# Last batch's bias add moved from ScalarE to VectorE with its statistics pulled earlier, and the ghost-row matmul moved forward inside the stencil accumulation

A Trainium2 kernel in raw Bass, reviewed for correctness before it was run.

## The reference

~~~python
import numpy as np
import jax
import jax.numpy as jnp
def _softmax(x, axis=-1):
    return jax.nn.softmax(x, axis=axis)
def _gelu(x):
    return jax.nn.gelu(x, approximate=True)
def _silu(x):
    return jax.nn.silu(x)
def _sigmoid(x):
    return jax.nn.sigmoid(x)
def _layernorm(x, axis=-1, eps=1e-05):
    m = jnp.mean(x, axis=axis, keepdims=True)
    v = jnp.var(x, axis=axis, keepdims=True)
    return (x - m) / jnp.sqrt(v + eps)
def _scatter_add(tgt, idx, src, axis=0):
    return tgt.at[idx].add(src)
def _segment_sum(src, seg, n):
    return jax.ops.segment_sum(src, seg, n)
kernel_name = 'mk_cond_seq_d2_seqx_r2_afaad2'
def setup_inputs(seed: int=0):
    np.random.seed(seed)
    _w = jnp.asarray
    def _rec_inputs():
        import jax
        import jax.numpy as jnp
        _rk = jax.random.key(seed)
        x = 0.4999 + 0.2886 * jax.random.normal(jax.random.fold_in(_rk, 1), (32, 512, 512), jnp.float32)
        _lenS = 512 - jax.random.randint(jax.random.fold_in(_rk, 7), (32,), 0, max(1, 512 // 4) + 1, jnp.int32)
        _lenS2 = 512 - jax.random.randint(jax.random.fold_in(_rk, 8), (32,), 0, max(1, 512 // 4) + 1, jnp.int32)
        condB_dt = jax.random.uniform(jax.random.fold_in(_rk, 11), (32,), jnp.float32, 0.0, 0.981965)
        itok_B_0_15 = jax.random.randint(jax.random.fold_in(_rk, 12), (32,), 0, 16, jnp.int32)
        return (x, condB_dt, itok_B_0_15)
    x, condB_dt, itok_B_0_15 = _rec_inputs()
    def _L0_cond_setup():
        import jax, jax.numpy as jnp
        import numpy as np
        B, NX, NY = (16, 512, 512)
        def _grad(f, axis):
            fm = jnp.moveaxis(f, axis, -1)
            g = (jnp.roll(fm, -1, -1) - jnp.roll(fm, 1, -1)) * 0.5
            g0 = (-3.0 * fm[..., 0] + 4.0 * fm[..., 1] - fm[..., 2]) * 0.5
            gN = (3.0 * fm[..., -1] - 4.0 * fm[..., -2] + fm[..., -3]) * 0.5
            g = g.at[..., 0].set(g0).at[..., -1].set(gN)
            return jnp.moveaxis(g, -1, axis)
        def _grad2(f, axis):
            fm = jnp.moveaxis(f, axis, -1)
            g = jnp.roll(fm, -1, -1) - 2.0 * fm + jnp.roll(fm, 1, -1)
            g0 = 2.0 * fm[..., 0] - 5.0 * fm[..., 1] + 4.0 * fm[..., 2] - fm[..., 3]
            gN = 2.0 * fm[..., -1] - 5.0 * fm[..., -2] + 4.0 * fm[..., -3] - fm[..., -4]
            g = g.at[..., 0].set(g0).at[..., -1].set(gN)
            return jnp.moveaxis(g, -1, axis)
        key = jax.random.key(seed)
        k1, k2, k3, k4 = jax.random.split(key, 4)
        f = jax.random.uniform(k1, (B, NX, NY), dtype=jnp.float32)
        A_grid = jax.random.normal(k2, (2, NX, NY), dtype=jnp.float32)
        B_grid = jax.random.uniform(k3, (3, NX, NY), dtype=jnp.float32)
        dt = jax.random.uniform(k4, (B,), dtype=jnp.float32)
        return {'f': f, 'A_grid': A_grid, 'B_grid': B_grid, 'dt': dt}
    _L0_cond_all = _L0_cond_setup()
    _L0_cond_in = {k: v for k, v in _L0_cond_all.items() if k in ('A_grid', 'B_grid')}
    del _L0_cond_all
    def _L1_cond_setup():
        import jax, jax.numpy as jnp
        import numpy as np
        B, S, D = (32, 512, 512)
        A = 128
        E = 16
        LN_EPS = 1e-05
        key = jax.random.key(seed)
        ks = jax.random.split(key, 10)
        s = lambda fan_in: 1.0 / np.sqrt(fan_in)
        return {'hidden_states': jax.random.normal(ks[0], (B, S, D), dtype=jnp.float32), 'domain_id': jax.random.randint(ks[1], (B,), 0, E, dtype=jnp.int64), 'down_W': jax.random.uniform(ks[2], (A, D), jnp.float32, -s(D), s(D)), 'down_b': jax.random.uniform(ks[3], (A,), jnp.float32, -s(D), s(D)), 'up_W': jax.random.uniform(ks[4], (D, A), jnp.float32, -s(A), s(A)), 'up_b': jax.random.uniform(ks[5], (D,), jnp.float32, -s(A), s(A)), 'expert_W': jax.random.uniform(ks[6], (E, A, A), jnp.float32, -s(A), s(A)), 'expert_b': jax.random.uniform(ks[7], (E, A), jnp.float32, -s(A), s(A)), 'domain_emb': jax.random.normal(ks[8], (E, A), dtype=jnp.float32), 'ln_gamma': jnp.ones((D,), jnp.float32), 'ln_beta': jnp.zeros((D,), jnp.float32)}
    _L1_cond_all = _L1_cond_setup()
    _L1_cond_in = {k: v for k, v in _L1_cond_all.items() if k in ('down_W', 'down_b', 'up_W', 'up_b', 'expert_W', 'expert_b', 'domain_emb', 'ln_gamma', 'ln_beta')}
    del _L1_cond_all
    return {'x': x, 'condB_dt': condB_dt, 'itok_B_0_15': itok_B_0_15, 'L0_cond_A_grid': _L0_cond_in['A_grid'], 'L0_cond_B_grid': _L0_cond_in['B_grid'], 'L1_cond_down_W': _L1_cond_in['down_W'], 'L1_cond_down_b': _L1_cond_in['down_b'], 'L1_cond_up_W': _L1_cond_in['up_W'], 'L1_cond_up_b': _L1_cond_in['up_b'], 'L1_cond_expert_W': _L1_cond_in['expert_W'], 'L1_cond_expert_b': _L1_cond_in['expert_b'], 'L1_cond_domain_emb': _L1_cond_in['domain_emb'], 'L1_cond_ln_gamma': _L1_cond_in['ln_gamma'], 'L1_cond_ln_beta': _L1_cond_in['ln_beta']}
def reference(x, condB_dt, itok_B_0_15, L0_cond_A_grid, L0_cond_B_grid, L1_cond_down_W, L1_cond_down_b, L1_cond_up_W, L1_cond_up_b, L1_cond_expert_W, L1_cond_expert_b, L1_cond_domain_emb, L1_cond_ln_gamma, L1_cond_ln_beta):
    import jax
    import jax.numpy as jnp
    def _L0_cond_ref(f, A_grid, B_grid, dt):
        import jax, jax.numpy as jnp
        import numpy as np
        B, NX, NY = (16, 512, 512)
        def _grad(f, axis):
            fm = jnp.moveaxis(f, axis, -1)
            g = (jnp.roll(fm, -1, -1) - jnp.roll(fm, 1, -1)) * 0.5
            g0 = (-3.0 * fm[..., 0] + 4.0 * fm[..., 1] - fm[..., 2]) * 0.5
            gN = (3.0 * fm[..., -1] - 4.0 * fm[..., -2] + fm[..., -3]) * 0.5
            g = g.at[..., 0].set(g0).at[..., -1].set(gN)
            return jnp.moveaxis(g, -1, axis)
        def _grad2(f, axis):
            fm = jnp.moveaxis(f, axis, -1)
            g = jnp.roll(fm, -1, -1) - 2.0 * fm + jnp.roll(fm, 1, -1)
            g0 = 2.0 * fm[..., 0] - 5.0 * fm[..., 1] + 4.0 * fm[..., 2] - fm[..., 3]
            gN = 2.0 * fm[..., -1] - 5.0 * fm[..., -2] + 4.0 * fm[..., -3] - fm[..., -4]
            g = g.at[..., 0].set(g0).at[..., -1].set(gN)
            return jnp.moveaxis(g, -1, axis)
        Af = A_grid[None] * f[:, None]
        Bf = B_grid[None] * f[:, None]
        gradv_Af = _grad(Af[:, 0], 1) + _grad(Af[:, 1], 2)
        gradvv_Bf = _grad2(Bf[:, 0], 1) + _grad2(Bf[:, 1], 2) + _grad(_grad(Bf[:, 2], 2), 1) + _grad(_grad(Bf[:, 2], 1), 2)
        df = -gradv_Af + gradvv_Bf * 0.5
        f_new = f + df * dt[:, None, None]
        return jnp.maximum(f_new, 0.0)
    def _L1_cond_ref(hidden_states, domain_id, down_W, down_b, up_W, up_b, expert_W, expert_b, domain_emb, ln_gamma, ln_beta):
        import jax, jax.numpy as jnp
        import numpy as np
        B, S, D = (32, 512, 512)
        A = 128
        E = 16
        LN_EPS = 1e-05
        residual = hidden_states
        hidden = jnp.einsum('bsd,ad->bsa', hidden_states, down_W) + down_b
        hidden = jax.nn.gelu(hidden, approximate=False)
        valid = (domain_id >= 0) & (domain_id < E)
        idx = jnp.clip(domain_id, 0, E - 1)
        Wsel = expert_W[idx]
        bsel = expert_b[idx]
        expert_out = jnp.einsum('bsa,boa->bso', hidden, Wsel) + bsel[:, None, :]
        domain_output = jnp.where(valid[:, None, None], expert_out, hidden)
        hidden = domain_output + domain_emb[idx][:, None, :]
        hidden = jnp.einsum('bsa,da->bsd', hidden, up_W) + up_b
        x = hidden + residual
        mu = jnp.mean(x, axis=-1, keepdims=True)
        var = jnp.mean(jnp.square(x - mu), axis=-1, keepdims=True)
        return (x - mu) * jax.lax.rsqrt(var + LN_EPS) * ln_gamma + ln_beta
    x = _L0_cond_ref(x, L0_cond_A_grid, L0_cond_B_grid, condB_dt)
    x = _L1_cond_ref(x, itok_B_0_15, L1_cond_down_W, L1_cond_down_b, L1_cond_up_W, L1_cond_up_b, L1_cond_expert_W, L1_cond_expert_b, L1_cond_domain_emb, L1_cond_ln_gamma, L1_cond_ln_beta)
    return x
_drawn_inputs = setup_inputs
def setup_inputs(seed=0):
    import zlib
    import numpy as np
    out = dict(_drawn_inputs(seed))
    spreads = {'L1_cond_ln_gamma': (1.0, 0.2), 'L1_cond_ln_beta': (0.0, 0.1)}
    factors = {'L1_cond_down_b': 8.0}
    for name, (base, spread) in spreads.items():
        noise = np.random.default_rng([zlib.crc32(name.encode()), seed]).standard_normal(out[name].shape)
        drawn = base * np.exp(spread * noise) if base else spread * noise
        out[name] = jnp.asarray(drawn.astype(out[name].dtype))
    for name, factor in factors.items():
        out[name] = (out[name] * factor).astype(out[name].dtype)
    return out
~~~

## The kernel before

This version passed the check below.

~~~python
import concourse.bass as bass
from concourse import mybir
from contextlib import ExitStack
def stencil_adapter_kernel(nc, x, dt_b, expert_id, A_grid, B_grid, down_W, down_b, up_W, up_b,
                           expert_W, expert_b, domain_emb, ln_gamma, ln_beta, out):
    fp32, i32 = mybir.dt.float32, mybir.dt.int32
    ALU, ACT, AX = mybir.AluOpType, mybir.ActivationFunctionType, mybir.AxisListType
    NB, S, DD = x.shape
    A, E = down_b.shape[0], expert_b.shape[0]
    P = 128
    T = S // P
    CB = DD // P
    H = DD // 2
    R = 4
    EDGE_OPS = 20
    LEAD = 4
    EPS = 1e-5
    KEEP0, KEEPN, ROWS = E, E + 1, E + 2
    V_UPB, V_DOWNB = ROWS, ROWS + CB
    GRAD = (3.0, -3.0, 1.0, 0.0)
    GRAD2 = (4.0, -6.0, 4.0, -1.0)
    EDGE = (-3.0, 4.0, -1.0)
    x_v = x.rearrange("b (p t) d -> b p (t d)", t=T)
    out_v = out.rearrange("b (p t) d -> b p (t d)", t=T)
    grid_v = [g.rearrange("c (p t) d -> c p t d", t=T) for g in (A_grid, B_grid)]
    comb_dram = nc.dram_tensor("comb_dram", [ROWS, P, DD + CB], fp32, kind="Internal").ap()
    ctx = ExitStack()
    with ctx:
        def sb(name, shape, dt=fp32):
            return ctx.enter_context(nc.sbuf_tensor(name, shape, dt))
        def pb(name, shape):
            return ctx.enter_context(nc.psum_tensor(name, shape, fp32))
        def sem(name):
            return ctx.enter_context(nc.semaphore(name))
        c_xp, c_xm, c_yp, c_ym, c_c, c_z = (sb(n, [P, T, DD]) for n in ("c_xp", "c_xm", "c_yp", "c_ym", "c_c", "c_z"))
        c_yghost = sb("c_yghost", [P, 2, T, 4])
        c_dedge = sb("c_dedge", [P, 2, T, 3])
        wide = sb("wide", [P, P + 4])
        ident, shift_up, shift_down = wide[:, 2:P + 2], wide[:, 3:P + 3], wide[:, 1:P + 1]
        dts = sb("dts", [P, 2])
        gamma, beta = sb("gamma", [P, DD]), sb("beta", [P, DD])
        downT = sb("downT", [P, CB, A])
        upT = sb("upT", [A, DD])
        vecT = sb("vecT", [P, P])
        biasT = sb("biasT", [P, CB, ROWS])
        rows = sb("rows", [1, NB], i32)
        ghosts = sb("ghosts", [P, DD])
        picks = sb("picks", [P, 2 * NB])
        minus_half, one_over_d, eps = (sb(n, [P, 2]) for n in ("minus_half", "one_over_d", "eps"))
        f = sb("f", [P, 2, T, DD])
        u = sb("u", [P, 2, T, DD])
        one = sb("one", [P, 1])
        U, V, Yp, Ym, C = (sb(n, [P, 2, T, H]) for n in ("U", "V", "Yp", "Ym", "C"))
        Z = sb("Z", [P, T, DD])
        D = sb("D", [P, 2, T, H])
        W = sb("W", [P, T, H])
        yg_part = sb("yg_part", [P, 2, T, 4])
        de_part = sb("de_part", [P, 2, T, 3])
        xT = sb("xT", [P, CB, S])
        xbT = sb("xbT", [P, CB, S])
        hT = sb("hT", [A, S])
        comb = sb("comb", [P, 2, DD + CB])
        total = sb("total", [P, 4, 2])
        neg_mean = sb("neg_mean", [P, 4, 2])
        squares = sb("squares", [P, 4, 2])
        spent = sb("spent", [P, 2, DD])
        var = sb("var", [P, 4, 2])
        var_eps = sb("var_eps", [P, 4, 2])
        rstd = sb("rstd", [P, 4, 2])
        g = sb("g", [P, 4, 2, DD])
        rf, rb2 = xT[:, 2:4, :], xbT[:, 2:4, :]
        ra0, rb0 = xT[:, 0:2, :], xbT[:, 0:2, :]
        far_f, far_b2 = spent[0:2 * NB, 0, :], spent[0:2 * NB, 1, :]
        w_far = sb("w_far", [2 * NB, 1])
        w_grad, w_grad2, w_z = (sb(n, [P, 2]) for n in ("w_grad", "w_grad2", "w_z"))
        dt2 = sb("dt2", [P, 1])
        halfX, halfY = g[:, 0:2, :, :], g[:, 2:4, :, :]
        flat = lambda v: v.rearrange("p a b d -> p (a b d)")
        downN = U[:, 0, :, :].rearrange("p t h -> p (t h)")[:, 0:DD]
        upN = U[:, 1, :, :].rearrange("p t h -> p (t h)")[:, 0:DD]
        vec_a = V[:, 0, 0, 0:P]
        vec_b = V[:, 1, 0, 0:P]
        expert = halfX.rearrange("p n j d -> p (n j d)").rearrange("p (e a) -> p e a", e=E)
        staged = sb("staged", [P, R, DD + CB])
        idx_i = sb("idx_i", [1, NB], i32)
        idx_w = sb("idx_w", [1, 4, NB])
        x_ps = [pb(f"x_ps{n}", [P, S]) for n in range(2)]
        u_ps = pb("u_ps", [P, T, H])
        y_ps = [pb(f"y_ps{n}", [P, DD]) for n in range(T)]
        names = ("ends_zeroed w_ready c_done expert_in small_in ids_in border_in vecs_in zeroed seeded wide_ready down_in up_in "
                 "half_ready sum_ready c_ready z_ready coef_ready edge_ready weights_t weights_ready vec_sum vec_t vec_ready bias_ps bias_ready "
                 "comb_ps_ready comb_sb_ready border_step ghosts_ready idx_step rows_ready "
                 "picks_ready u_ready u_ps_ready z_done d_done xp_done edge_parts edges_done xm_done uv_done y_done "
                 "x_ready x_taken xb_ready h_ready hid_ready y_ready total_done mean_done squares_done g_done var_done ve_done rstd_ready out_ready")
        s = {n: sem(n) for n in names.split()}
        grid_in = {n: sem(f"grid_in_{n}") for n in ("A0", "B0", "A1", "B1", "B2")}
        f_in = [sem(f"f_in{k}") for k in range(2)]
        comb_in = [sem(f"comb_in{k}") for k in range(2)]
        comb_stored = [sem(f"comb_stored{k}") for k in range(R)]
        stored = [sem(f"stored{n}") for n in range(4)]
        def known(n, least=1):
            return not isinstance(n, int) or n >= least
        def batch_loads(b, k):
            return (b - k) * 16 + 32
        def batch_combs(b, k):
            return (b - k) * 8 + 16
        def all_batches(eng, body):
            for b in range(LEAD):
                body(b, b % 2)
            with eng.Fori(LEAD // 2, NB // 2 - 1) as i:
                body(i * 2, 0)
                body(i * 2 + 1, 1)
            body(NB - 2, 0), body(NB - 1, 1)
        def pair_of(b, k, h, back):
            q = b * 2 + (h - back)
            return (q, (2 * k + h - back) % 4) if known(q, 0) else None
        block = ctx.enter_context(nc.Block())
        @block.sync
        def _(sp):
            sp.dma_start(downN, down_W).then_inc(s["down_in"], 16)
            sp.dma_start(upN.rearrange("p (c a) -> p c a", c=CB), up_W.rearrange("(c p) a -> p c a", p=P)).then_inc(s["up_in"], 16)
            sp.wait_ge(s["zeroed"], 2)
            sp.dma_start(vec_a[0:E, :], expert_b).then_inc(s["vecs_in"], 16)
            sp.dma_start(vec_b[0:E, :], domain_emb).then_inc(s["vecs_in"], 16)
            sp.dma_start(vec_b[KEEP0:KEEP0 + 1, :], domain_emb[0:1, :]).then_inc(s["vecs_in"], 16)
            sp.dma_start(vec_b[KEEPN:KEEPN + 1, :], domain_emb[E - 1:E, :]).then_inc(s["vecs_in"], 16)
            sp.dma_start(vec_b[V_UPB:V_UPB + CB, :], up_b.rearrange("(c p) -> c p", p=P)).then_inc(s["vecs_in"], 16)
            sp.dma_start(vec_b[V_DOWNB:V_DOWNB + 1, :], down_b.rearrange("(a p) -> a p", a=1)).then_inc(s["vecs_in"], 16)
            sp.dma_start(idx_i[:, :], expert_id.rearrange("(a b) -> a b", a=1)).then_inc(s["ids_in"], 16)
            sp.dma_start(c_xp[:, :, :], grid_v[1][0]).then_inc(grid_in["B0"], 16)
            sp.dma_start(c_xm[:, :, :], grid_v[0][0]).then_inc(grid_in["A0"], 16)
            sp.dma_start(c_yp[:, :, :], grid_v[1][1]).then_inc(grid_in["B1"], 16)
            sp.dma_start(c_ym[:, :, :], grid_v[0][1]).then_inc(grid_in["A1"], 16)
            sp.dma_start(f[:, 0, :, :], x_v[0]).then_inc(f_in[0], 16)
            sp.dma_start(dts[:, 0:1], dt_b[0:1].partition_broadcast(P)).then_inc(f_in[0], 16)
            sp.dma_start(c_z[:, :, :], grid_v[1][2]).then_inc(grid_in["B2"], 16)
            sp.wait_ge(s["coef_ready"], 2)
            sp.wait_ge(s["zeroed"], 3)
            sp.dma_start(c_xp[0:1, 0, :], ghosts[0:1, :]).then_inc(s["ends_zeroed"], 16)
            sp.dma_start(c_xm[P - 1:P, T - 1, :], ghosts[0:1, :]).then_inc(s["ends_zeroed"], 16)
            sp.wait_ge(s["sum_ready"], 1)
            sp.dma_start(expert, expert_W.rearrange("e p a -> p e a")).then_inc(s["expert_in"], 16)
            for m in range(2):
                for side in range(2):
                    r0 = 2 * m + (0, S - 4)[side]
                    p0 = 2 * NB * m + NB * side
                    p1 = p0 + NB
                    sp.dma_start(rf[p0:p1, :, :], x[:, r0:r0 + 2, :]).then_inc(s["border_in"], 16)
                    sp.dma_start(dt2[p0:p1, :], dt_b.rearrange("(b a) -> b a", a=1)).then_inc(s["border_in"], 16)
                    for dst, src in ((ra0[p0:p1], A_grid[0]), (rb0[p0:p1], B_grid[0]), (rb2[p0:p1, :, :], B_grid[2])):
                        sp.dma_start(dst, src[r0:r0 + 2, :].partition_broadcast(NB)).then_inc(s["border_in"], 16)
            for side in range(2):
                other, p0 = (S - 1, 0)[side], NB * side
                sp.dma_start(far_f[p0:p0 + NB, :], x[:, other, :]).then_inc(s["border_in"], 16)
                sp.dma_start(far_b2[p0:p0 + NB, :], B_grid[2][other].partition_broadcast(NB)).then_inc(s["border_in"], 16)
            sp.dma_start(f[:, 1, :, :], x_v[1]).then_inc(f_in[1], 16)
            sp.dma_start(dts[:, 1:2], dt_b[1:2].partition_broadcast(P)).then_inc(f_in[1], 16)
            def comb_store(i, k):
                sp.wait_ge(s["comb_sb_ready"], i * R + (k + 1))
                sp.dma_start(comb_dram[i * R + k], staged[:, k, :]).then_inc(comb_stored[k], 16)
            with sp.Fori(1, E // R) as i:
                for k in range(R):
                    comb_store(i - 1, k)
            for k in range(R):
                comb_store(E // R - 1, k)
            for k in range(2):
                comb_store(E // R, k)
            for k in range(R):
                sp.wait_ge(comb_stored[k], 16 * (E // R + (k < 2)))
            sp.wait_ge(s["rows_ready"], 1)
            def table_row(b):
                return sp.value_load(rows[0:1, bass.ds(b, 1)], min_val=0, max_val=ROWS - 1)
            def load_comb(e, k):
                sp.dma_start(comb[:, k, :], comb_dram[bass.ds(e, 1), :, :].rearrange("a p d -> p (a d)")).then_inc(comb_in[k], 16)
            load_comb(table_row(0), 0)
            def store_pair(q, slot):
                b2, th = q
                n = slot
                src = g[:, n, :, :].rearrange("p a d -> p (a d)")
                sp.dma_start(out_v[bass.ds(b2, 1), :, th * 2 * DD:(th + 1) * 2 * DD].rearrange("a p d -> p (a d)"),
                             src).then_inc(stored[n], 16)
            def body(b, k):
                next_row = None if isinstance(b, int) and b == NB - 1 else table_row(b + 1)
                following = b + 2 if isinstance(b, int) else sp.snap(b + 2)
                if known(b, 2):
                    for back, th in ((3, 1), (2, 0)):
                        if known(b, back):
                            sp.wait_ge(s["out_ready"], (b - back) * 2 + (th + 1))
                            store_pair((b - back, th), (2 * (k - back) + th) % 4)
                if not (isinstance(b, int) and b >= NB - 2):
                    sp.wait_ge(s["uv_done"], b * 2 + 2)
                    sp.wait_ge(s["y_done"], b * 2 + 2)
                    sp.dma_start(f[:, k, :, :], x_v[bass.ds(following, 1), :, :].rearrange("a p d -> p (a d)")
                                 ).then_inc(f_in[k], 16)
                    sp.dma_start(dts[:, k:k + 1], dt_b[bass.ds(following, 1)].partition_broadcast(P)).then_inc(f_in[k], 16)
                if next_row is not None:
                    if known(b):
                        sp.wait_ge(s["y_ready"], b * T)
                    load_comb(next_row, 1 - k)
            all_batches(sp, body)
            for q in range(2 * NB - 5, 2 * NB):
                sp.wait_ge(s["out_ready"], q + 1)
                store_pair((q // 2, q % 2), q % 4)
            for n in range(4):
                sp.wait_ge(stored[n], 16 * (NB // 2))
        @block.gpsimd
        def _(pool):
            pool.memset(wide[:, :], 0.0).then_inc(s["seeded"], 1)
            for tile, value in ((minus_half, -0.5), (one_over_d, 1.0 / DD), (eps, EPS), (one, 1.0)):
                pool.memset(tile[:, :], value).then_inc(s["seeded"], 1)
            pool.wait_ge(s["seeded"], 1)
            for n, first in enumerate((2, P + 2, 2 - P)):
                if n:
                    pool.wait_ge(s["wide_ready"], n)
                pool.affine_select(out=wide[:, :], in_=wide[:, :], compare_op=ALU.not_equal, fill=1.0,
                                   base=first, pattern=[[-1, P + 4]], channel_multiplier=1).then_inc(s["wide_ready"], 1)
            pool.wait_ge(s["half_ready"], 2)
            pool.tensor_tensor(out=c_c[:, :, :], in0=halfX.rearrange("p a b d -> p (a b) d"), in1=halfY.rearrange("p a b d -> p (a b) d"),
                               op=ALU.add).then_inc(s["sum_ready"], 1)
            pool.wait_ge(s["coef_ready"], 4)
            def products(b, k, h):
                J = slice(H * h, H * h + H)
                pool.wait_ge(s["u_ready"], b + 1)
                if known(b):
                    pool.wait_ge(s["x_ready"], (b - 1) * CB + (2 * h + 2))
                q = pair_of(b, k, h, 5)
                if q:
                    inverse_deviation(*q)
                e4, e3 = (slice(0, 4), slice(0, 3)) if h == 0 else (slice(DD - 4, DD), slice(DD - 3, DD))
                if known(b):
                    pool.wait_ge(s["edges_done"], (b - 1) * 2 + (h + 1))
                elif h == 0:
                    pool.wait_ge(s["edge_ready"], EDGE_OPS)
                pool.tensor_tensor(out=yg_part[:, h, :, :], in0=u[:, k, :, e4], in1=c_yghost[:, h, :, :], op=ALU.mult)
                pool.tensor_tensor(out=de_part[:, h, :, :], in0=u[:, k, :, e3], in1=c_dedge[:, h, :, :], op=ALU.mult).then_inc(s["edge_parts"], 1)
                a, lo, n = (1, 0, H - 1) if h == 0 else (0, H - 1, H)
                pool.tensor_tensor(out=Ym[:, h, :, a:a + n], in0=u[:, k, :, lo:lo + n], in1=c_ym[:, :, lo:lo + n], op=ALU.mult)
                lo, n = (1, H) if h == 0 else (H + 1, H - 1)
                last = pool.tensor_tensor(out=Yp[:, h, :, 0:n], in0=u[:, k, :, lo:lo + n], in1=c_yp[:, :, lo:lo + n], op=ALU.mult)
                if h == 0:
                    pool.wait_ge(s["w_ready"], b * 2 + 1)
                    last = pool.tensor_tensor(out=C[:, h, :, :], in0=f[:, k, :, J], in1=W[:, :, :], op=ALU.mult)
                last.then_inc(s["y_done"], 1)
            def inverse_deviation(q, n):
                pool.wait_ge(s["squares_done"], q * 2 + 2)
                pool.tensor_tensor(out=var[:, n, :], in0=squares[:, n, :], in1=one_over_d[:, :], op=ALU.mult).then_inc(s["var_done"], 1)
                pool.wait_ge(s["var_done"], q + 1)
                pool.tensor_tensor(out=var_eps[:, n, :], in0=var[:, n, :], in1=eps[:, :], op=ALU.add).then_inc(s["ve_done"], 1)
                pool.wait_ge(s["ve_done"], q + 1)
                pool.tensor_tensor(out=rstd[:, n, :], in0=var_eps[:, n, :], in1=minus_half[:, :], op=ALU.pow).then_inc(s["rstd_ready"], 1)
            def body(b, k):
                for h in range(2):
                    products(b, k, h)
            all_batches(pool, body)
            for q in range(2 * NB - 5, 2 * NB):
                inverse_deviation(q, q % 4)
        @block.scalar
        def _(act):
            act.wait_ge(s["weights_t"], 1)
            act.activation(downT[:, :, :].rearrange("p c a -> p (c a)"), x_ps[0][:, :], ACT.Copy).then_inc(s["weights_ready"], 1)
            act.wait_ge(s["weights_t"], 2)
            act.activation(upT[:, :], x_ps[1][:, :], ACT.Copy).then_inc(s["weights_ready"], 1)
            act.wait_ge(s["vec_t"], 1)
            act.activation(vecT[:, :], y_ps[1][:, 0:P], ACT.Copy).then_inc(s["vec_ready"], 1)
            act.wait_ge(s["vec_ready"], 1)
            act.wait_ge(s["bias_ps"], 1)
            for c in range(CB):
                act.activation(biasT[:, c, :], y_ps[0][:, c * P:c * P + ROWS], ACT.Identity,
                               bias=vecT[:, V_UPB + c:V_UPB + c + 1]).then_inc(s["bias_ready"], 1)
            act.wait_ge(s["bias_ready"], CB)
            act.wait_ge(grid_in["B0"], 16)
            act.activation(flat(halfX), c_xp[:, :, :].rearrange("p t d -> p (t d)"), ACT.Copy, scale=0.5).then_inc(s["half_ready"], 1)
            act.wait_ge(grid_in["B1"], 16)
            act.activation(flat(halfY), c_yp[:, :, :].rearrange("p t d -> p (t d)"), ACT.Copy, scale=0.5).then_inc(s["half_ready"], 1)
            def scale_by_dt(b, k):
                act.wait_ge(f_in[k], batch_loads(b, k))
                if known(b, 2):
                    act.wait_ge(s["uv_done"], (b - 1) * 2)
                    act.wait_ge(s["y_done"], (b - 1) * 2)
                act.activation(u[:, k, :, :].rearrange("p t d -> p (t d)"), f[:, k, :, :].rearrange("p t d -> p (t d)"),
                               ACT.Copy, scale=dts[:, k:k + 1]).then_inc(s["u_ready"], 1)
            def scale_half(b, k, h):
                if known(b) or h:
                    act.wait_ge(s["uv_done"], b * 2 + h)
                act.activation(u_ps[:, :, :], f[:, k, :, H * h:H * h + H], ACT.Copy,
                               scale=dts[:, k:k + 1]).then_inc(s["u_ps_ready"], 1)
            def centre_weights(b, k, h):
                if h:
                    act.wait_ge(s["y_done"], b * 2 + 1)
                elif known(b):
                    act.wait_ge(s["uv_done"], b * 2)
                act.activation(W[:, :, :], c_c[:, :, H * h:H * h + H], ACT.Identity, bias=one[:, :],
                               scale=dts[:, k:k + 1]).then_inc(s["w_ready"], 1)
            scale_by_dt(0, 0)
            scale_half(0, 0, 0)
            act.dma_start(gamma[:, :], ln_gamma.partition_broadcast(P)).then_inc(s["small_in"], 16)
            act.dma_start(beta[:, :], ln_beta.partition_broadcast(P)).then_inc(s["small_in"], 16)
            act.wait_ge(grid_in["B2"], 16)
            act.activation(c_z[:, :, :].rearrange("p t d -> p (t d)"), c_z[:, :, :].rearrange("p t d -> p (t d)"), ACT.Copy, scale=0.25).then_inc(s["z_ready"], 1)
            act.wait_ge(s["sum_ready"], 1)
            act.activation(c_c[:, :, :].rearrange("p t d -> p (t d)"), c_c[:, :, :].rearrange("p t d -> p (t d)"), ACT.Copy, scale=-2.0).then_inc(s["c_ready"], 1)
            act.wait_ge(s["c_ready"], 1)
            act.wait_ge(s["seeded"], 5)
            centre_weights(0, 0, 0)
            def comb_out(i, k, src):
                if known(i):
                    act.wait_ge(comb_stored[k], i * 16)
                act.activation(staged[:, k, DD:DD + CB], biasT[:, :, bass.ds(i * R + k, 1)].rearrange("p c a -> p (c a)"), ACT.Copy)
                act.activation(staged[:, k, 0:DD], src, ACT.Copy).then_inc(s["comb_sb_ready"], 1)
            def comb_row(i, k):
                act.wait_ge(s["comb_ps_ready"], i * R + (k + 1))
                comb_out(i, k, y_ps[k][:, :])
            for k in range(R):
                comb_row(0, k)
            scale_half(0, 0, 1)
            centre_weights(0, 0, 1)
            with act.Fori(1, E // R) as i:
                for k in range(R):
                    comb_row(i, k)
            for k in range(2):
                comb_out(E // R, k, upT[:, :])
            def statistics(q, n):
                if known(q):
                    act.wait_ge(s["squares_done"], q * 2)
                for j in range(2):
                    act.wait_ge(s["y_ready"], q * 2 + (j + 1))
                    act.activation(spent[:, j, :], y_ps[2 * (n % 2) + j][:, :], ACT.Identity,
                                   accum_out=total[:, n, j:j + 1]).then_inc(s["total_done"], 1)
                act.wait_ge(s["total_done"], q * 2 + 2)
                act.activation(neg_mean[:, n, :], total[:, n, :], ACT.Copy, scale=-1.0 / DD).then_inc(s["mean_done"], 1)
                act.wait_ge(s["mean_done"], q + 1)
                for j in range(2):
                    act.activation(spent[:, j, :], y_ps[2 * (n % 2) + j][:, :], ACT.Square, bias=neg_mean[:, n, j:j + 1],
                                   accum_out=squares[:, n, j:j + 1]).then_inc(s["squares_done"], 1)
            def body(b, k):
                last = isinstance(b, int) and b == NB - 1
                if known(b, 2):
                    statistics((b - 2) * 2 + 1, (2 * k + 1) % 4)
                if isinstance(b, int) and b == 0:
                    scale_by_dt(1, 1)
                    scale_half(1, 1, 0)
                    centre_weights(1, 1, 0)
                if known(b):
                    act.wait_ge(s["h_ready"], b + 0)
                    act.wait_ge(s["xb_ready"], b * CB)
                for c in range(CB):
                    act.wait_ge(s["x_ready"], b * CB + (c + 1))
                    if isinstance(b, int) and b == 0 and c == 0:
                        act.wait_ge(s["ghosts_ready"], 1)
                    act.activation(xT[:, c, :], x_ps[(c + k) % 2][:, :], ACT.Relu).then_inc(s["x_taken"], 1)
                    if c == 1 and known(b):
                        if not last:
                            scale_half(b + 1, 1 - k, 0)
                            centre_weights(b + 1, 1 - k, 0)
                        statistics((b - 1) * 2, (2 * (k - 1)) % 4)
                    if c == 2 and not (isinstance(b, int) and b >= NB - 2):
                        scale_by_dt(b + 2, k)
                if not last:
                    scale_half(b + 1, 1 - k, 1)
                    centre_weights(b + 1, 1 - k, 1)
                act.wait_ge(comb_in[k], batch_combs(b, k))
                if known(b):
                    act.wait_ge(s["y_ready"], b * T)
                act.wait_ge(s["x_taken"], b * CB + CB)
                for c in range(CB):
                    act.activation(xbT[:, c, :], xT[:, c, :], ACT.Identity,
                                   bias=comb[:, k, DD + c:DD + c + 1]).then_inc(s["xb_ready"], 1)
                act.wait_ge(s["h_ready"], b + 1)
                act.activation(hT[:, :], x_ps[(CB + k) % 2][:, :], ACT.Gelu, bias=vecT[:, V_DOWNB:V_DOWNB + 1]).then_inc(s["hid_ready"], 1)
            all_batches(act, body)
            for q in range(2 * NB - 3, 2 * NB):
                statistics(q, q % 4)
        @block.tensor
        def _(pe):
            pe.wait_ge(s["wide_ready"], 3)
            pe.wait_ge(s["down_in"], 16)
            for c in range(CB):
                last = pe.transpose(x_ps[0][:, c * P:c * P + P], downN[:, c * P:c * P + P], ident)
            last.then_inc(s["weights_t"], 1)
            pe.wait_ge(s["up_in"], 16)
            for c in range(CB):
                last = pe.transpose(x_ps[1][:, c * P:c * P + P], upN[:, c * P:c * P + P], ident)
            last.then_inc(s["weights_t"], 1)
            pe.wait_ge(s["vec_sum"], 1)
            pe.transpose(y_ps[1][:, 0:P], vec_a, ident).then_inc(s["vec_t"], 1)
            pe.wait_ge(s["weights_ready"], 2)
            pe.wait_ge(s["vec_ready"], 1)
            for c in range(CB):
                last = pe.matmul(y_ps[0][:, c * P:c * P + ROWS], upT[:, c * P:c * P + P], vecT[:, 0:ROWS], start=True, stop=True)
            last.then_inc(s["bias_ps"], 1)
            def comb_row(i, k):
                if isinstance(i, int) and (i, k) == (0, 0):
                    pe.wait_ge(s["expert_in"], 16)
                if known(i):
                    pe.wait_ge(s["comb_sb_ready"], i * R + (k + 1 - R))
                pe.matmul(y_ps[k][:, :], expert[:, i * R + k, :], upT[:, :], start=True, stop=True).then_inc(s["comb_ps_ready"], 1)
            pe.wait_ge(s["bias_ready"], CB)
            for k in range(R):
                comb_row(0, k)
            for i in range(1, E // R):
                for k in range(R):
                    comb_row(i, k)
            def stencil(b, k, h):
                pe.wait_ge(s["y_done"], b * 2 + (h + 1))
                pe.wait_ge(s["uv_done"], b * 2 + (h + 1))
                for c in (2 * h, 2 * h + 1):
                    if c >= 2:
                        pe.wait_ge(s["x_taken"], b * CB + (c - 1))
                    elif known(b):
                        pe.wait_ge(*((s["x_taken"], b * CB), (s["hid_ready"], b + 0))[c])
                    bank, cols, loc = x_ps[(c + k) % 2], slice(c * P, c * P + P), slice((c % 2) * P, (c % 2) * P + P)
                    def add(term, t_out, place=ident, start=False):
                        pe.matmul(bank[:, t_out * P:t_out * P + P], term, place, start=start, stop=False,
                                  is_transpose=True, skip_group_check=True)
                    for t in range(T):
                        add(C[:, h, t, loc], t, start=(t == 0))
                    for t in range(T):
                        add(Yp[:, h, t, loc], t)
                    for t in range(T):
                        add(Ym[:, h, t, loc], t)
                    for t in range(T):
                        add(U[:, h, t, loc], (t - 1) % T, shift_up if t == 0 else ident)
                    if c:
                        for t in range(T):
                            add(D[:, h, t, loc], (t - 1) % T, shift_up if t == 0 else ident)
                    for t in range(T):
                        add(V[:, h, t, loc], (t + 1) % T, shift_down if t == T - 1 else ident)
                    if isinstance(b, int) and b == 0 and c == 0:
                        pe.wait_ge(s["ghosts_ready"], 1)
                    pick = picks[:, :].rearrange("p (s b) -> p b s", b=NB)[:, bass.ds(b, 1), :].rearrange("p a s -> p (a s)")
                    pe.matmul(bank[:, 0:S:S - 1], ghosts[:, cols], pick, start=False, stop=True,
                              skip_group_check=True).then_inc(s["x_ready"], 1)
            def up(b, k, th):
                for t in (2 * th, 2 * th + 1):
                    if t == 0:
                        pe.wait_ge(s["hid_ready"], b + 1)
                        pe.wait_ge(comb_in[k], batch_combs(b, k))
                        pe.wait_ge(s["xb_ready"], b * CB + CB)
                    if known(b) and t == 2 * th:
                        pe.wait_ge(s["out_ready"], (b - 1) * 2 + (th + 1))
                    pe.matmul(y_ps[t][:, :], hT[:, t * P:t * P + P], comb[:, k, 0:DD], start=True, stop=False, skip_group_check=True)
                    for c in range(CB):
                        last = pe.matmul(y_ps[t][:, c * P:c * P + P], xbT[:, c, t * P:t * P + P], ident, start=False,
                                         stop=(c == CB - 1), is_transpose=True, skip_group_check=True)
                    last.then_inc(s["y_ready"], 1)
            def down(b, k):
                pe.wait_ge(s["x_taken"], b * CB + CB)
                for c in range(CB):
                    last = pe.matmul(x_ps[(CB + k) % 2][:, :], downT[:, c, :], xT[:, c, :], start=(c == 0), stop=(c == CB - 1))
                last.then_inc(s["h_ready"], 1)
            def body(b, k):
                for h in range(2):
                    stencil(b, k, h)
                    if known(b):
                        up(b - 1, 1 - k, h)
                down(b, k)
            all_batches(pe, body)
            for th in range(2):
                up(NB - 1, 1, th)
        @block.vector
        def _(dve):
            dve.memset(vec_a, 0.0).then_inc(s["zeroed"], 1)
            dve.memset(vec_b, 0.0).then_inc(s["zeroed"], 1)
            dve.memset(ghosts[:, :], 0.0).then_inc(s["zeroed"], 1)
            for r in range(4):
                p0, col = 2 * NB * (r // 2), slice(r % 2, r % 2 + 1)
                for w, first, last, scale in ((w_grad, GRAD[r], -GRAD[3 - r], 0.5), (w_grad2, GRAD2[r], GRAD2[3 - r], 0.5),
                                              (w_z, GRAD[r], -GRAD[3 - r], 0.25)):
                    dve.memset(w[p0:p0 + NB, col], first * scale)
                    dve.memset(w[p0 + NB:p0 + 2 * NB, col], last * scale).then_inc(s["border_step"], 1)
            dve.memset(w_far[0:NB, :], -0.25)
            dve.memset(w_far[NB:2 * NB, :], 0.25).then_inc(s["border_step"], 1)
            n_border = [13]
            dve.wait_ge(s["wide_ready"], 3)
            dve.tensor_tensor(out=picks[:, :], in0=ident[:, 0:2 * NB], in1=ident[:, 2 * NB:4 * NB], op=ALU.add).then_inc(s["picks_ready"], 1)
            dve.wait_ge(s["ids_in"], 16)
            dve.tensor_scalar(idx_w[:, 0, :], idx_i[:, :], 0.0, float(E - 1), ALU.max, ALU.min).then_inc(s["idx_step"], 1)
            dve.tensor_scalar(idx_w[:, 1, :], idx_i[:, :], 0.0, float(KEEP0), ALU.is_lt, ALU.mult).then_inc(s["idx_step"], 1)
            dve.tensor_scalar(idx_w[:, 2, :], idx_i[:, :], float(E - 1), float(KEEPN - (E - 1)), ALU.is_gt, ALU.mult).then_inc(s["idx_step"], 1)
            dve.wait_ge(s["idx_step"], 3)
            dve.tensor_tensor(out=idx_w[:, 3, :], in0=idx_w[:, 0, :], in1=idx_w[:, 1, :], op=ALU.add).then_inc(s["idx_step"], 1)
            dve.wait_ge(s["idx_step"], 4)
            dve.tensor_tensor(out=rows[:, :], in0=idx_w[:, 3, :], in1=idx_w[:, 2, :], op=ALU.add).then_inc(s["rows_ready"], 1)
            dve.wait_ge(s["vecs_in"], 96)
            dve.tensor_tensor(out=vec_a, in0=vec_a, in1=vec_b, op=ALU.add).then_inc(s["vec_sum"], 1)
            def grids(plus, minus, half, n):
                hv = half.rearrange("p a b d -> p (a b) d")
                dve.wait_ge(s["half_ready"], n + 1)
                dve.scalar_tensor_tensor(out=plus[:, :, :], in0=minus[:, :, :], scalar=-0.5, in1=hv,
                                         op0=ALU.mult, op1=ALU.add).then_inc(s["coef_ready"], 1)
                dve.wait_ge(s["coef_ready"], 1 + 2 * n)
                dve.scalar_tensor_tensor(out=minus[:, :, :], in0=minus[:, :, :], scalar=0.5, in1=hv,
                                         op0=ALU.mult, op1=ALU.add).then_inc(s["coef_ready"], 1)
            dve.wait_ge(grid_in["A0"], 16)
            grids(c_xp, c_xm, halfX, 0)
            dve.wait_ge(grid_in["A1"], 16)
            dve.wait_ge(grid_in["B1"], 16)
            n_edge = 0
            for side in range(2):
                for j in range(4):
                    r = j if side == 0 else 3 - j
                    col = j if side == 0 else DD - 4 + j
                    sign = 1.0 if side == 0 else -1.0
                    w = c_yghost[:, side, :, j]
                    dve.tensor_scalar(w, c_yp[:, :, col], 0.5 * GRAD2[r], None, ALU.mult).then_inc(s["edge_ready"], 1)
                    n_edge += 1
                    if GRAD[r]:
                        dve.wait_ge(s["edge_ready"], n_edge)
                        dve.scalar_tensor_tensor(out=w, in0=c_ym[:, :, col], scalar=0.5 * sign * GRAD[r], in1=w,
                                                 op0=ALU.mult, op1=ALU.add).then_inc(s["edge_ready"], 1)
                        n_edge += 1
            dve.wait_ge(s["edge_ready"], n_edge)
            grids(c_yp, c_ym, halfY, 1)
            dve.wait_ge(s["z_ready"], 1)
            for side in range(2):
                for j in range(3):
                    r = j if side == 0 else 2 - j
                    col = j if side == 0 else DD - 3 + j
                    sign = 1.0 if side == 0 else -1.0
                    dve.tensor_scalar(c_dedge[:, side, :, j], c_z[:, :, col], sign * EDGE[r], None, ALU.mult).then_inc(s["edge_ready"], 1)
                    n_edge += 1
            assert n_edge == EDGE_OPS
            dve.wait_ge(s["edge_ready"], EDGE_OPS)
            dve.wait_ge(s["coef_ready"], 4)
            def row_ghosts():
                def step(ins):
                    ins.then_inc(s["border_step"], 1)
                    n_border[0] += 1
                def settle():
                    dve.wait_ge(s["border_step"], n_border[0])
                dve.wait_ge(s["border_in"], 24 * 16)
                settle()
                step(dve.tensor_scalar(rf[:, :, :], rf[:, :, :], dt2[:, :], None, ALU.mult))
                step(dve.tensor_scalar(far_f, far_f, dt2[0:2 * NB, :], None, ALU.mult))
                settle()
                for r in range(2):
                    step(dve.scalar_tensor_tensor(out=rb2[:, r, :], in0=rb2[:, r, :], scalar=w_z[:, r:r + 1], in1=rf[:, r, :],
                                                  op0=ALU.mult, op1=ALU.mult))
                    step(dve.scalar_tensor_tensor(out=ra0[:, r, :], in0=ra0[:, r, :], scalar=w_grad[:, r:r + 1], in1=rf[:, r, :],
                                                  op0=ALU.mult, op1=ALU.mult))
                    step(dve.scalar_tensor_tensor(out=rb0[:, r, :], in0=rb0[:, r, :], scalar=w_grad2[:, r:r + 1], in1=rf[:, r, :],
                                                  op0=ALU.mult, op1=ALU.mult))
                step(dve.scalar_tensor_tensor(out=far_b2, in0=far_b2, scalar=w_far[:, :], in1=far_f, op0=ALU.mult, op1=ALU.mult))
                settle()
                step(dve.tensor_tensor(out=ra0[:, :, :], in0=ra0[:, :, :], in1=rb0[:, :, :], op=ALU.add))
                step(dve.tensor_tensor(out=rb2[:, 0, :], in0=rb2[:, 0, :], in1=rb2[:, 1, :], op=ALU.add))
                settle()
                step(dve.tensor_tensor(out=ra0[:, 0, :], in0=ra0[:, 0, :], in1=ra0[:, 1, :], op=ALU.add))
                step(dve.tensor_tensor(out=rb2[0:2 * NB, 0, :], in0=rb2[0:2 * NB, 0, :], in1=far_b2, op=ALU.add))
                settle()
                z, d = rb2[:, 0, :], rb2[:, 1, :]
                step(dve.tensor_tensor(out=d[:, 1:DD - 1], in0=z[:, 0:DD - 2], in1=z[:, 2:DD], op=ALU.subtract))
                for col, j1, j2, sign in ((0, 1, 2, 1.0), (DD - 1, DD - 2, DD - 3, -1.0)):
                    e = d[:, col:col + 1]
                    step(dve.tensor_scalar(e, z[:, col:col + 1], -sign * EDGE[0], None, ALU.mult))
                    settle()
                    for jj, wgt in ((j1, EDGE[1]), (j2, EDGE[2])):
                        step(dve.scalar_tensor_tensor(out=e, in0=z[:, jj:jj + 1], scalar=-sign * wgt, in1=e, op0=ALU.mult, op1=ALU.add))
                        settle()
                dve.wait_ge(s["ends_zeroed"], 32)
                dve.tensor_tensor(out=ghosts[:, :], in0=ra0[:, 0, :], in1=d, op=ALU.add).then_inc(s["ghosts_ready"], 1)
            def row_terms(b, k, h):
                n = b * 2 + h
                J = slice(H * h, H * h + H)
                dve.wait_ge(s["u_ready"], b + 1)
                if known(b):
                    dve.wait_ge(s["x_ready"], (b - 1) * CB + (2 * h + 2))
                if h == 0:
                    dve.tensor_tensor(out=Z[:, :, H:H + 1], in0=u[:, k, :, H:H + 1], in1=c_z[:, :, H:H + 1], op=ALU.mult)
                dve.wait_ge(s["u_ps_ready"], n + 1)
                dve.tensor_tensor(out=Z[:, :, J], in0=u_ps[:, :, :], in1=c_z[:, :, J], op=ALU.mult).then_inc(s["z_done"], 1)
                q = pair_of(b, k, h, 5)
                if q:
                    finish(*q)
                if isinstance(b, int) and n == 0:
                    dve.wait_ge(s["ends_zeroed"], 32)
                dve.tensor_tensor(out=U[:, h, :, :], in0=u_ps[:, :, :], in1=c_xp[:, :, J], op=ALU.mult).then_inc(s["xp_done"], 1)
                dve.wait_ge(s["z_done"], n + 1)
                if h == 0:
                    dve.tensor_tensor(out=D[:, h, :, 1:H], in0=Z[:, :, 2:H + 1], in1=Z[:, :, 0:H - 1], op=ALU.subtract).then_inc(s["d_done"], 1)
                else:
                    dve.tensor_tensor(out=D[:, h, :, 0:H - 1], in0=Z[:, :, H + 1:DD], in1=Z[:, :, H - 1:DD - 2], op=ALU.subtract).then_inc(s["d_done"], 1)
                dve.wait_ge(s["edge_parts"], n + 1)
                ghost, edge = (Ym[:, h, :, 0:1], D[:, h, :, 0:1]) if h == 0 else (Yp[:, h, :, H - 1:H], D[:, h, :, H - 1:H])
                dve.tensor_reduce(ghost, yg_part[:, h, :, :], AX.X, ALU.add)
                dve.tensor_reduce(edge, de_part[:, h, :, :], AX.X, ALU.add).then_inc(s["edges_done"], 1)
                dve.tensor_tensor(out=u_ps[:, :, :], in0=u_ps[:, :, :], in1=c_xm[:, :, J], op=ALU.mult).then_inc(s["xm_done"], 1)
                if h == 1:
                    dve.wait_ge(s["w_ready"], b * 2 + 2)
                    dve.tensor_tensor(out=C[:, h, :, :], in0=f[:, k, :, J], in1=W[:, :, :], op=ALU.mult)
                dve.wait_ge(s["d_done"], n + 1)
                dve.wait_ge(s["edges_done"], n + 1)
                if h == 0:
                    dve.wait_ge(s["xp_done"], n + 1)
                    dve.tensor_tensor(out=U[:, h, :, 0:P], in0=U[:, h, :, 0:P], in1=D[:, h, :, 0:P], op=ALU.add)
                dve.wait_ge(s["xm_done"], n + 1)
                dve.tensor_tensor(out=V[:, h, :, :], in0=u_ps[:, :, :], in1=D[:, h, :, :], op=ALU.subtract).then_inc(s["uv_done"], 1)
            def centre(q, n):
                if isinstance(q, int) and q == 0:
                    dve.wait_ge(s["small_in"], 32)
                for j in range(2):
                    y = y_ps[2 * (n % 2) + j][:, :]
                    dve.wait_ge(s["squares_done"], q * 2 + (j + 1))
                    dve.scalar_tensor_tensor(out=y, in0=y, scalar=neg_mean[:, n, j:j + 1],
                                             in1=gamma[:, :], op0=ALU.add, op1=ALU.mult).then_inc(s["g_done"], 1)
            def finish(q, n):
                if isinstance(q, int) and q == 0:
                    dve.wait_ge(s["comb_ps_ready"], E)
                if known(q, 4):
                    dve.wait_ge(stored[n], (q - n) * 4)
                dve.wait_ge(s["rstd_ready"], q + 1)
                dve.wait_ge(s["g_done"], q * 2 + 2)
                for j in range(2):
                    last = dve.scalar_tensor_tensor(out=g[:, n, j, :], in0=y_ps[2 * (n % 2) + j][:, :], scalar=rstd[:, n, j:j + 1], in1=beta[:, :],
                                                    op0=ALU.mult, op1=ALU.add)
                last.then_inc(s["out_ready"], 1)
            def norm_slot(b, k, h):
                q = pair_of(b, k, h, 4)
                if q:
                    centre(*q)
            def body(b, k):
                for h in range(2):
                    row_terms(b, k, h)
                    if isinstance(b, int) and (b, h) == (0, 0):
                        row_ghosts()
                    norm_slot(b, k, h)
            dve.wait_ge(s["weights_t"], 2)
            dve.wait_ge(s["vec_t"], 1)
            all_batches(dve, body)
            for m in range(5):
                q = 2 * NB - 4 + m
                finish(q - 1, (q - 1) % 4)
                if q < 2 * NB:
                    centre(q, q % 4)
_INS = ['x', 'condB_dt', 'itok_B_0_15', 'L0_cond_A_grid', 'L0_cond_B_grid', 'L1_cond_down_W', 'L1_cond_down_b',
        'L1_cond_up_W', 'L1_cond_up_b', 'L1_cond_expert_W', 'L1_cond_expert_b', 'L1_cond_domain_emb',
        'L1_cond_ln_gamma', 'L1_cond_ln_beta']
def kernel(**inputs):
    import numpy as _np
    import concourse.bacc as _bacc
    from concourse import mybir as _mybir
    from concourse.bass_utils import run_bass_kernel_spmd as _run
    nc = _bacc.Bacc("TRN2", target_bir_lowering=False, num_devices=1)
    arrays, args = {}, []
    for name in _INS:
        a = _np.ascontiguousarray(inputs[name])
        arrays[f"in_{name}_dram"] = a
        args.append(nc.dram_tensor(f"in_{name}_dram", a.shape, _mybir.dt.from_np(a.dtype), kind="ExternalInput").ap())
    args.append(nc.dram_tensor("out_0_dram", inputs["x"].shape, _mybir.dt.float32, kind="ExternalOutput").ap())
    stencil_adapter_kernel(nc, *args)
    r = _run(nc, [arrays], core_ids=[0])
    return r.results[0]["out_0_dram"]
~~~

## The change

The change shortens the tail of the pipeline. In the last batch ScalarE computes the statistics of pair 61 where it used to add the bias to `xbT`, and VectorE does that bias add between two of its own tail steps. In the stencil, the matmul that adds the boundary ghost rows is issued right after the `C` transposes. The last `V` transpose then closes the accumulation and signals `x_ready`.

~~~diff
--- before.py
+++ after.py
@@ -357,19 +357,22 @@
                         scale_by_dt(b + 2, k)
                 if not last:
                     scale_half(b + 1, 1 - k, 1)
                     centre_weights(b + 1, 1 - k, 1)
-                act.wait_ge(comb_in[k], batch_combs(b, k))
-                if known(b):
-                    act.wait_ge(s["y_ready"], b * T)
-                act.wait_ge(s["x_taken"], b * CB + CB)
-                for c in range(CB):
-                    act.activation(xbT[:, c, :], xT[:, c, :], ACT.Identity,
-                                   bias=comb[:, k, DD + c:DD + c + 1]).then_inc(s["xb_ready"], 1)
+                if last:
+                    statistics((b - 1) * 2 + 1, (2 * k + 3) % 4)
+                else:
+                    act.wait_ge(comb_in[k], batch_combs(b, k))
+                    if known(b):
+                        act.wait_ge(s["y_ready"], b * T)
+                    act.wait_ge(s["x_taken"], b * CB + CB)
+                    for c in range(CB):
+                        act.activation(xbT[:, c, :], xT[:, c, :], ACT.Identity,
+                                       bias=comb[:, k, DD + c:DD + c + 1]).then_inc(s["xb_ready"], 1)
                 act.wait_ge(s["h_ready"], b + 1)
                 act.activation(hT[:, :], x_ps[(CB + k) % 2][:, :], ACT.Gelu, bias=vecT[:, V_DOWNB:V_DOWNB + 1]).then_inc(s["hid_ready"], 1)
             all_batches(act, body)
-            for q in range(2 * NB - 3, 2 * NB):
+            for q in range(2 * NB - 2, 2 * NB):
                 statistics(q, q % 4)
         @block.tensor
         def _(pe):
             pe.wait_ge(s["wide_ready"], 3)
@@ -408,13 +411,17 @@
                         pe.wait_ge(s["x_taken"], b * CB + (c - 1))
                     elif known(b):
                         pe.wait_ge(*((s["x_taken"], b * CB), (s["hid_ready"], b + 0))[c])
                     bank, cols, loc = x_ps[(c + k) % 2], slice(c * P, c * P + P), slice((c % 2) * P, (c % 2) * P + P)
-                    def add(term, t_out, place=ident, start=False):
-                        pe.matmul(bank[:, t_out * P:t_out * P + P], term, place, start=start, stop=False,
-                                  is_transpose=True, skip_group_check=True)
+                    def add(term, t_out, place=ident, start=False, stop=False):
+                        return pe.matmul(bank[:, t_out * P:t_out * P + P], term, place, start=start, stop=stop,
+                                         is_transpose=True, skip_group_check=True)
                     for t in range(T):
                         add(C[:, h, t, loc], t, start=(t == 0))
+                    if isinstance(b, int) and b == 0 and c == 0:
+                        pe.wait_ge(s["ghosts_ready"], 1)
+                    pick = picks[:, :].rearrange("p (s b) -> p b s", b=NB)[:, bass.ds(b, 1), :].rearrange("p a s -> p (a s)")
+                    pe.matmul(bank[:, 0:S:S - 1], ghosts[:, cols], pick, start=False, stop=False, skip_group_check=True)
                     for t in range(T):
                         add(Yp[:, h, t, loc], t)
                     for t in range(T):
                         add(Ym[:, h, t, loc], t)
@@ -423,14 +430,10 @@
                     if c:
                         for t in range(T):
                             add(D[:, h, t, loc], (t - 1) % T, shift_up if t == 0 else ident)
                     for t in range(T):
-                        add(V[:, h, t, loc], (t + 1) % T, shift_down if t == T - 1 else ident)
-                    if isinstance(b, int) and b == 0 and c == 0:
-                        pe.wait_ge(s["ghosts_ready"], 1)
-                    pick = picks[:, :].rearrange("p (s b) -> p b s", b=NB)[:, bass.ds(b, 1), :].rearrange("p a s -> p (a s)")
-                    pe.matmul(bank[:, 0:S:S - 1], ghosts[:, cols], pick, start=False, stop=True,
-                              skip_group_check=True).then_inc(s["x_ready"], 1)
+                        last = add(V[:, h, t, loc], (t + 1) % T, shift_down if t == T - 1 else ident, stop=(t == T - 1))
+                    last.then_inc(s["x_ready"], 1)
             def up(b, k, th):
                 for t in (2 * th, 2 * th + 1):
                     if t == 0:
                         pe.wait_ge(s["hid_ready"], b + 1)
@@ -594,8 +597,15 @@
                     dve.wait_ge(s["xp_done"], n + 1)
                     dve.tensor_tensor(out=U[:, h, :, 0:P], in0=U[:, h, :, 0:P], in1=D[:, h, :, 0:P], op=ALU.add)
                 dve.wait_ge(s["xm_done"], n + 1)
                 dve.tensor_tensor(out=V[:, h, :, :], in0=u_ps[:, :, :], in1=D[:, h, :, :], op=ALU.subtract).then_inc(s["uv_done"], 1)
+            def add_bias(b, k):
+                dve.wait_ge(comb_in[k], batch_combs(b, k))
+                dve.wait_ge(s["y_ready"], b * T)
+                dve.wait_ge(s["x_taken"], b * CB + CB)
+                for c in range(CB):
+                    dve.tensor_scalar(xbT[:, c, :], xT[:, c, :], comb[:, k, DD + c:DD + c + 1], None,
+                                      ALU.add).then_inc(s["xb_ready"], 1)
             def centre(q, n):
                 if isinstance(q, int) and q == 0:
                     dve.wait_ge(s["small_in"], 32)
                 for j in range(2):
@@ -629,8 +639,10 @@
             all_batches(dve, body)
             for m in range(5):
                 q = 2 * NB - 4 + m
                 finish(q - 1, (q - 1) % 4)
+                if m == 1:
+                    add_bias(NB - 1, 1)
                 if q < 2 * NB:
                     centre(q, q % 4)
 _INS = ['x', 'condB_dt', 'itok_B_0_15', 'L0_cond_A_grid', 'L0_cond_B_grid', 'L1_cond_down_W', 'L1_cond_down_b',
         'L1_cond_up_W', 'L1_cond_up_b', 'L1_cond_expert_W', 'L1_cond_expert_b', 'L1_cond_domain_emb',
~~~

## The check

The check is the build for the chip, then a run in the instruction-level simulator with its race detector on. The run must end, and the outputs must be finite and agree with the reference within bounds. The ways it can end:

A. it passes
B. a data race: two accesses to the same memory (SBUF, PSUM or DRAM) that nothing orders, a PSUM bank conflict among them
C. a semaphore race: a wait that different increments can meet, or an increment or clear that is not ordered with a wait and can change what the wait sees
D. deadlock or hang: instructions wait on each other for ever, whether the build finds the cycle, the simulator stops, or the run times out
E. NaN or inf turns up in an output or on the way
F. wrong values: finite, but they differ from the reference by more than the check allows
G. a read of memory that was never written or still holds another tile's data, or an access out of bounds
H. the build refuses the kernel: no space, an operand or instruction that the hardware rules do not allow, or a check of the builder such as low-precision accumulation
I. the chip stops the program with an error

## The review, before the run

Constants: NB=32, CB=T=4. The last batch is b=31, k=1, always a static call, so `if last:` never meets a register value.

**Deadlock in the tail (highest risk).**
- ScalarE in batch 31 runs statistics(59), two Relus, statistics(60), two Relus, statistics(61), then Gelu.
- statistics(61) needs `y_ready` 123 and 124, from up(30, th=1). That waits `out_ready` ≥ 29·2+2 = 60, which finish(59) gives at VectorE tail m=0.
- finish(59) needs `rstd_ready` 60 (squares 120, from statistics(59)) and `g_done` 120 (centre(59), in VectorE body 31, h=1). Neither depends on the moved code.
- At m=1, finish(60) needs squares 122 from statistics(60), which precedes statistics(61).
- `add_bias(31,1)` then needs `comb_in[1]` ≥ 30·8+16 = 256 (16 odd-batch loads of 16), `y_ready` ≥ 124 and `x_taken` ≥ 128. All three come without `xb_ready` 128.
- up(31,0) needs `hid_ready` 32, `xb_ready` 128 and `out_ready` 61. up(31,1) needs `out_ready` 62 from finish(61), after `add_bias`. There is no cycle.

**`xb_ready` now has two incrementing engines.** This place deserves the least trust.
- ScalarE gives 31·4 = 124 and VectorE gives 4, so the total of 128 matches the wait in `up`.
- PE waited for 124 in up(30) before producing `y_ready` 124, which `add_bias` awaits. ScalarE's increments and PE's wait are therefore ordered before VectorE's increments.
- ScalarE's own wait for 124 at the top of body 31 precedes its Relus, and `add_bias` waits for their `x_taken` 128. No wait can be met by the wrong increment.

**`xbT`, `xT`, `comb`.**
- The earlier readers of `xbT` (up(30)) and its earlier ScalarE writes are ordered before `add_bias` by `y_ready` 124.
- `xT` is complete at `x_taken` 128 and is not written again.
- `comb[:, 1]` receives no later load.
- The operand `comb[:, k, DD + c:DD + c + 1]` is a [P,1] fp32 scalar, and the `tensor_scalar(..., None, ALU.add)` form is already used elsewhere with `mult`.

**`hT` before Gelu.** The last batch lost the explicit `y_ready` wait. statistics(61) waits for 124, and `h_ready` 32 follows up(30) in PE order, so the overwrite is safe.

**Statistics slots.**
- (2·1+3)%4 = 1 = 61%4, so the banks are `y_ps[2]` and `y_ps[3]`, the ones up(30, th=1) wrote.
- The remaining range is 62..63, so every q is done once.
- Reuse of slot 1 of `neg_mean` and `squares` follows finish(59), hence centre(57) and finish(57).
- `spent` is protected by `squares_done` ≥ 122.

**PSUM banks at the end.** ScalarE reads `y_ps[2..3]` while VectorE finishes `y_ps[0..1]`. up(31,0) writes banks 0 and 1 only after finish(60). centre(61) waits for each Square. There is no shared bank.

**Stencil accumulation.**
- The `C` transpose with `start=(t == 0)` clears the bank's bits, and the four `C` transposes write all 512 columns.
- The Trainium skill's PSUM page says a matmul without the first flag adds where the bit is set. The ghost matmul on columns 0 and 511 therefore adds onto `C`, and later terms add onto it. Only the rounding order changes.
- Closing on a transpose covering part of the bank has precedent in `up`, which uses `stop=(c == CB - 1), is_transpose=True` and increments `y_ready` there.
- `last.then_inc(s["x_ready"], 1)` is inside the c loop, so there are still four increments per batch. The skill's TensorE page has matmuls completing in order, so this increment covers the ghost matmul and all source reads.

**Earlier `ghosts_ready` wait.** `row_ghosts` follows row_terms(0,0,0) on VectorE and needs only `border_in`, `ends_zeroed` and its own steps. None needs a stencil result. `picks` is written earlier on VectorE, ahead of the same signal.

**Numerics and build.** VectorE's fp32 add matches the Identity activation with bias. No buffer or bank was added, and shapes are unchanged.

Chances: A 93%, B 1.5%, C 2%, D 1%, E 0.3%, F 1%, G 0.2%, H 0.8%, I 0.2%.

Forecast: A

## The result

The version passed the check.

## Which parts matter

Each of these was run through the same check:

- the change without its part at lines 361 to 367 (from `act.wait_ge(comb_in[k], batch_combs(b, k))`) of the kernel before: failed with a data race ("RaceCondition: Single-core race (core 0) / WRITE(xbT) without proper synchronization with prior op WRITE(xbT) which is Activation instruction #798, but this WRITE is only synchronized with Activation instructions through #797. / Prior Instruction I-1286 : ACT Activation wait:S[x_taken]>=128 out=[dt.float32@xbT_set:[[2048, 128], [1, 512]]] in=[dt.float32@xT_set:[[2048, 128], [1, 512]], dt.float32@comb_set+1028:[[1032, 128], [1, 1]], 1, 0] func=ActivationFunctionType.Identity  update:S[xb_ready]++1")
- the change without its part at lines 427 to 432 (from `add(V[:, h, t, loc], (t + 1) % T, shift_down if t == T - 1 else ident)`) of the kernel before: passed the check

## Why

**The `xbT` hand-over in batch 31.** ScalarE writes `xbT` in batches 0 to 30. In batch 31 the `if last:` branch gives that place to `statistics((b - 1) * 2 + 1, (2 * k + 3) % 4)`, and VectorE writes instead through `add_bias(NB - 1, 1)`. The wait `dve.wait_ge(s["y_ready"], b * T)` is 124, the last increment of `up(30, ...)`. PE had waited there for `xb_ready` ≥ 124, so every ScalarE write and PE read of the old `xbT` comes first.

The first left-out run decides this place. With ScalarE's bias add kept in every batch, the detector reports two unordered `WRITE(xbT)`. The earlier write is ScalarE's c=0 add of batch 31. Its wait `S[x_taken]>=128` is 31·4+4, and `comb_set+1028` is element 516+512 of the [P, 2, 516] tile, so k=1. VectorE's `x_taken` wait is met by the fourth Relu, which comes directly before that add in ScalarE's code order, so it cannot cover the add.

**`xb_ready` with two incrementing engines.** ScalarE gives 31·4 = 124 and VectorE gives 4, and `up(31, 0)` waits for 128. VectorE's bias add starts only after PE has passed its wait for 124 and, through `x_taken` 128, after ScalarE has passed its own wait for 124, so no wait can be met by the wrong engine.

**No cycle in the tail.** VectorE's order is `finish(59)`, `centre(60)`, `finish(60)`, `add_bias`, `centre(61)`, `finish(61)`, `centre(62)`. PE's `up(30, 1)` waits for `out_ready` 60 from `finish(59)`, then gives `y_ready` 124, which `add_bias` awaits. Two misplacements would hang (not run):
- Before `finish(59)`, `add_bias` would wait for `y_ready` 124 while PE waited for `out_ready` 60, which VectorE had not reached.
- After `centre(62)`, VectorE would wait there for squares of pair 62. These need `up(31, 0)`, which waits for `xb_ready` 128 from the `add_bias` behind it.

**Statistics run once per pair.** Pair 61 now runs inside batch 31 and the tail range starts at 62. Adding the branch without moving the range would repeat pair 61 (not run). Moving the range without the branch loses pair 61. Read literally, the first left-out run is in that state, since line 371 lies outside the part put back, but the report names only the race. The slot is (2+3)%4 = 1 = 61%4.

**The ghost matmul.** It follows all four `C` transposes. The first has `start=(t == 0)`, and together they write all 512 columns, so the ghost adds onto columns 0 and 511. Before the `C` loop it would have been lost: the start clears the bits and `C` overwrites (not run). `x_ready` still rises once per c, now on the last `V` transpose. The earlier `ghosts_ready` wait is safe because `row_ghosts` needs no stencil result.

**Not settled.** The second left-out run passed. Read literally, only the end of the loop was put back. The early ghost matmul then stayed as well, and the ghost term was added twice on rows 0 and 511 of each batch. In that case the check's bounds do not notice a doubled term on 2 of 512 rows, and the ghost's value rests on reading the code. If the early matmul was removed too, the run shows only that the old place works. The text does not say which. No run shows whether the tail became shorter.

## On a chip

The code accumulates fp32 transposes and matmuls in one bank. The Trainium skill's PSUM page (PSUM — Partial Sum Buffer) reports that an fp32 transpose sets the written bits on trn2, but nothing shown runs this mixed chain on a chip. The gain in tail time is also unmeasured, and this rests on nothing shown.

## The review in hindsight

The forecast was right. The deciding step was tracing `xb_ready` as 124 from ScalarE plus 4 from VectorE, and tying VectorE's start to `y_ready` 124, which PE gives only after consuming the 124. The review called that hand-over the place deserving least trust. The first left-out run confirms the area is delicate, though it broke as a data race on `xbT` and not as a semaphore race.

The deadlock trace was also sound in its order of `finish(59)`, `up(30, 1)` and `add_bias`. It did not count the `stored[n]` waits inside `finish`. Those lines are unchanged and are met: `finish(61)` asks 240 of `stored[1]`, which is fifteen stores through pair 57, and that store sits in the sync engine's batch 31.

On the ghost matmul, "Only the rounding order changes" follows from the code. The second left-out run means the check's pass may be weak support for it.

## What to carry to other kernels

When one trip of a loop moves a write to another engine, check that the old engine's write is skipped on exactly that trip. Also check that the new engine waits on something downstream of the old engine's earlier writes and of their readers. In the first left-out run, a wait on an earlier instruction of the same engine did not cover the next one. When a matmul moves inside an accumulation group, check that it comes after the one with the start flag, since that flag clears the written bits of the whole bank on every quadrant its output touches, and do not count on a pass to vouch for a term that touches few rows.
